# A change to a kernel

A Trainium2 kernel in Tile. Each change is traced through the code before it is run; then its result is given, and at the end why.

## The inputs

From the reference program:

~~~python
kernel_name = 'mk_cond_resid_d4_seqx_r4_9c0c0f'
~~~

The reference program's inputs, by name, type and shape:

~~~text
x: float32 [32, 64, 512]
itok_B_1_198: int32 [32]
itok_B_0_3: int32 [32]
itok_B_0_6: int32 [32]
itok_Bx257_0_4111: int32 [32, 257]
itok_B_37_3939: int32 [32]
L0_cond_weights: float32 [200, 64, 64]
L1_cond_W_base: float32 [512, 512]
L1_cond_Wt: float32 [512, 512]
L1_cond_A: float32 [4, 16, 512]
L1_cond_B_w: float32 [4, 512, 16]
L1_cond_Wp: float32 [512, 512]
L1_cond_scaling: float32 [4]
L2_cond_W: float32 [512, 512]
L2_cond_A: float32 [8, 16, 512]
L2_cond_Bm: float32 [8, 512, 16]
L2_cond_scalings: float32 [8]
L3_cond_Wq: float32 [512, 512]
L3_cond_Wk: float32 [256, 512]
L3_cond_Wv: float32 [256, 512]
L3_cond_Wo: float32 [512, 512]
L3_cond_q_norm_scale: float32 [64]
L3_cond_k_norm_scale: float32 [64]
L3_cond_k_blocks: float32 [4112, 4, 16, 64]
L3_cond_v_blocks: float32 [4112, 4, 16, 64]
~~~

## The kernel

This version passes the check below. Parts that the changes do not touch are left out, as marked.

~~~python
from contextlib import ExitStack
import concourse.bass as bass
import concourse.tile as tile
from concourse import mybir
from concourse._compat import with_exitstack
from concourse.masks import make_identity
F32 = mybir.dt.float32
I32 = mybir.dt.int32
AF = mybir.ActivationFunctionType
ALU = mybir.AluOpType
AX = mybir.AxisListType
PSUM = bass.MemoryType.PSUM
DRAM = bass.MemoryType.DRAM
B, T, D = 32, 64, 512
P = 128
NT = B * T // P
NC = D // P
H, G, HD = 8, 4, 64
BLOCK, NBLK, WINDOW = 16, 257, 256
WBLK = 21
WPOS = WBLK * BLOCK
KC = WPOS // 3
ENT = 5
E1, R1, E2, R2 = 4, 16, 8, 16
KV1, KVB = 3, 8
SCALE = 256.0**-0.5
EPS = 1e-6
# ... lines 28 to 33 left out
def cond_resid_kernel(
# ... lines 35 to 53 left out
    wqT: bass.AP,
    wkvT: bass.AP,
    woT: bass.AP,
    qns: bass.AP,
    kns: bass.AP,
    cache: bass.AP,
    invf: bass.AP,
    out: bass.AP,
):
    nc = tc.nc
    ctx.enter_context(
# ... lines 65 to 69 left out
    first.enter_context(
        tc.manual_schedule(engines={mybir.EngineType.DVE, mybir.EngineType.Activation})
    )
    const = ctx.enter_context(tc.tile_pool(name="const", bufs=1))
    wts = ctx.enter_context(tc.tile_pool(name="wts", bufs=1))
    keep = ctx.enter_context(tc.tile_pool(name="keep", bufs=1))
    dram = ctx.enter_context(tc.tile_pool(name="dram", bufs=1, space=DRAM))
    phase = ExitStack()
    lin = phase.enter_context(tc.tile_pool(name="lin", bufs=1))
# ... lines 79 to 84 stand in the diff
    def bank(name):
# ... lines 86 to 92 stand in the diff
    w0g = [lin.tile([P, PER, HD], F32, name=f"w0g{n}") for n in range(NG)]
    wds = [lin.tile([P, PER, P], F32, name=f"wd{n}") for n in range(2)]
    wq_s = wts.tile([P, NC, D], F32, name="wq_s")
    wkv_s = wts.tile([P, NC, D], F32, tag="kvo", name="wkv_s")
    prep_stack = ExitStack()
    prep = prep_stack.enter_context(tc.tile_pool(name="prep", bufs=1))
    NF = HD // 2
    ang = prep.tile([P, NT, NF], F32, name="ang")
    turns = prep.tile([P, NT * NF], F32, name="turns")
    red = prep.tile([P, NT * NF], F32, name="red")
    wbT_s = prep.tile([P, NC, D], F32, name="wbT_s")
    wb_s = prep.tile([P, NC, D], F32, name="wb_s")
    w2_s = prep.tile([P, NC, D], F32, name="w2_s")
    a2_s = prep.tile([P, NC, P], F32, name="a2_s")
    a1_s = prep.tile([P, NC, 2, N1], F32, name="a1_s")
    wt_s = prep.tile([P, NC, D], F32, name="wt_s")
# ... lines 109 to 115 stand in the diff
    def load_x(i):
        x0s[i] = xs.tile([P, D], F32, tag="x0", name=f"x0_{i}", bufs=6)
        nc.sync.dma_start(x0s[i], x[i * P : (i + 1) * P, :])
    part_i = const.tile([P, 1], I32, name="part_i")
    nc.gpsimd.iota(part_i, [[0, 1]], base=0, channel_multiplier=1)
    def part(op, by, name):
        ti = const.tile([P, 1], I32, name=name + "_i")
        nc.vector.tensor_scalar(ti, part_i, by, None, op0=op)
        tf = const.tile([P, 1], F32, name=name)
        nc.vector.tensor_copy(tf, ti)
        return tf
    t_p = part(ALU.bitwise_and, T - 1, "t_p")
# ... lines 128 to 144 stand in the diff
    adapters = []
    for name, idx, scal, ne in (("m_l1", idx1, scal1, E1), ("m_l2", idx2, scal2, E2)):
        ii = prep.tile([P, B], I32, name=name + "_i")
        nc.sync.dma_start(ii, idx.partition_broadcast(P))
        sb = prep.tile([P, ne], F32, name=name + "_s")
        nc.sync.dma_start(sb, scal.partition_broadcast(P))
        adapters.append((name, ne, ii, sb))
    for i in range(4):
        load_x(i)
    ident = const.tile([P, P], F32, name="ident")
    make_identity(nc, ident)
    for wd in wds:
# ... lines 157 to 166 stand in the diff
    def product_T(f, w, name):
        pt = bank(name)
# ... lines 169 to 179 stand in the diff
    for ic in range(NC):
        for k in range(NC):
            nc.tensor.transpose(
                turned_w[k][:, ic * P : (ic + 1) * P], wbT_s[:, ic, k * P : (k + 1) * P], ident
            )
    for k in range(NC):
# ... lines 186 to 197 stand in the diff
    for h in range(2):
        rows = slice(h * T, (h + 1) * T)
        mine = cond_f.rearrange("p (i h) -> p h i", h=2)[rows, h, :]
        nc.vector.tensor_scalar(
            wrow[rows, :], mine, float(T), t_p[rows, :], op0=ALU.mult, op1=ALU.add
        )
    def gather_w0(j):
        for n in range(PER):
            i = j * PER + n
            nc.gpsimd.indirect_dma_start(
                out=w0g[j][:, n, :],
                out_offset=None,
# ... lines 210 to 245 stand in the diff
        nc.vector.tensor_scalar(p1, p1, 4, None, op0=ALU.arith_shift_right)
        ws = const.tile([n, ki.shape[1]], F32, name=name + "_ws")
        nc.vector.tensor_scalar(ws, p1, -float(BLOCK), 0.0, op0=ALU.add, op1=ALU.max)
        nc.vector.tensor_scalar(ws, ws, float(NBLK - WBLK), None, op0=ALU.min)
        s0i = const.tile([n, ki.shape[1]], I32, name=name + "_s0i")
        nc.vector.tensor_scalar(s0i, ki, 4, None, op0=ALU.arith_shift_right)
# ... lines 252 to 272 stand in the diff
            want[:, w : w + 1],
            tab_f,
            op0=ALU.is_equal,
# ... lines 276 to 281 stand in the diff
    b_sel = {}
    m2T = prep.tile([P, D], F32, name="m2T")
    c12T = prep.tile([P, P], F32, name="c12T")
# ... lines 285 to 292 stand in the diff
                lhsT=wb_s[:, k, ic * P : (ic + 1) * P],
                rhs=w2_s[:, k, :],
                start=k == 0,
                stop=k == NC - 1,
# ... lines 297 to 302 stand in the diff
            for k in range(NC):
                nc.tensor.matmul(
                    pt[:, ic * n : (ic + 1) * n],
                    lhsT=w[:, k, ic * P : (ic + 1) * P],
                    rhs=f[:, k, :],
                    start=k == 0,
# ... lines 309 to 342 stand in the diff
    nc.vector.tensor_scalar(
        at_i, part_i, 4, E1 - 1, op0=ALU.logical_shift_right, op1=ALU.bitwise_and
    )
    e1_p = const.tile([P, 1], F32, name="e1_p")
    nc.vector.tensor_copy(e1_p, at_i)
    masks, index_f = [], []
    for (name, ne, ii, sb), ep in zip(adapters, (e1_p, e_p)):
        fi = prep.tile([P, B], F32, name=name + "_f")
        nc.vector.tensor_copy(fi, ii)
        index_f.append(fi)
        sx = prep.tile([P, ne], F32, name=name + "_x")
        sp = prep.tile([P, 1], F32, name=name + "_p")
        nc.vector.scalar_tensor_tensor(
# ... lines 356 to 359 left out
            op0=ALU.is_equal,
            op1=ALU.mult,
            accum_out=sp,
        )
        m = prep.tile([P, B], F32, name=name)
        nc.vector.tensor_scalar(m, fi, ep, sp, op0=ALU.is_equal, op1=ALU.mult)
        masks.append(m)
    pick1 = prep.tile([P, B, R1], F32, name="pick1")
    pick2 = prep.tile([P, B, R1], F32, name="pick2")
    for pick, m, n in ((pick2, masks[1], P), (pick1, masks[0], N1)):
        nc.vector.tensor_tensor(
            pick[:n],
            m[:n, :].unsqueeze(2).to_broadcast([n, B, R1]),
# ... lines 373 to 414 stand in the diff
        pos.unsqueeze(2).to_broadcast([P, NT, NF]),
        iv.unsqueeze(1).to_broadcast([P, NT, NF]),
        op=ALU.mult,
    )
    angf = ang.rearrange("p i f -> p (i f)")
    def turns_of(quarter):
        nc.vector.tensor_scalar(turns, angf, 1.0 / TWO_PI, quarter, op0=ALU.mult, op1=ALU.add)
        nc.vector.tensor_scalar(turns, turns, ROUND, None, op0=ALU.add)
        nc.vector.tensor_scalar(turns, turns, -ROUND, None, op0=ALU.add)
    def within_half(quarter):
        last = angf
        for part_of in (PI_1, PI_2, PI_3):
            nc.vector.scalar_tensor_tensor(
                red, turns, -part_of, last, op0=ALU.mult, op1=ALU.add
            )
            last = red
# ... lines 431 to 462 stand in the diff
        for c in chunks:
            nc.tensor.matmul(
                picked[c, 1],
                lhsT=m2T[:, c * P : (c + 1) * P],
                rhs=pick2.rearrange("p b r -> p (b r)"),
# ... lines 468 to 470 left out
        for c in chunks:
            for n in range(2):
                rows = slice(n * N1, (n + 1) * N1)
                nc.tensor.matmul(
                    picked[c, n],
                    lhsT=m1T[rows, c * P : (c + 1) * P],
                    rhs=pick1[rows].rearrange("p b r -> p (b r)"),
                    start=n == 0,
                    stop=True,
                )
# ... lines 481 to 486 stand in the diff
    )
    l_p = const.tile([P, 1], F32, name="l_p")
    nc.vector.tensor_copy(l_p, l_i)
    mine_e = const.tile([P, B], F32, name="mine_e")
    nc.vector.tensor_scalar(index_f[1], index_f[1], float(E1), None, op0=ALU.add)
    nc.vector.tensor_tensor(mine_e, index_f[1], index_f[0], op=ALU.subtract)
    nc.vector.scalar_tensor_tensor(
        mine_e, mine_e, l_p, index_f[0], op0=ALU.mult, op1=ALU.add
    )
    brow = const.tile([P, SETS], I32, name="brow")
    for q in range(Q):
        rows = slice(q * 2 * R1, (q + 1) * 2 * R1)
        nc.vector.tensor_scalar(
            brow[rows, :],
            mine_e.rearrange("p (s q) -> p q s", q=Q)[rows, q, :],
            float(R1),
            off_p[rows, :],
            op0=ALU.mult,
            op1=ALU.add,
        )
    own = const.tile([P, Q], F32, name="own")
    nc.vector.tensor_scalar(own, io_e[:, :Q], q_p, None, op0=ALU.is_equal)
    zs = {}
    def gather_ranked(j):
        b_sel[j] = xs.tile([P, 2, D], F32, tag="b_sel", name=f"b_sel_{j}")
        for n in range(2 * j, 2 * j + 2):
            nc.gpsimd.indirect_dma_start(
                out=b_sel[j][:, n % 2, :],
                out_offset=None,
                in_=ranked,
                in_offset=bass.IndirectOffsetOnAxis(ap=brow[:, n : n + 1], axis=0),
            )
    HT = GT // 2
# ... lines 520 to 541 stand in the diff
        zs[j] = z
    def layers12(j):
        into = x3p.tile([P, NC, GT], F32, name=f"x3T_{j}")
        pls = [bank(f"x3_{j}_{o}") for o in range(NC)]
        for o, pl in enumerate(pls):
            for c in range(NC):
                nc.tensor.matmul(
                    pl,
                    lhsT=mm_s[:, c, o * P : (o + 1) * P],
                    rhs=xTs[j][:, c, :],
# ... lines 552 to 554 left out
        for o, pl in enumerate(pls):
            for n in range(2):
                to = slice(n * HT, (n + 1) * HT)
                nc.tensor.matmul(
                    pl[:, to],
                    lhsT=b_sel[j][:, n, o * P : (o + 1) * P],
                    rhs=zs[j][:, to],
# ... lines 562 to 564 left out
            nc.scalar.copy(into[:, o, :], pl)
        xTs[j] = into
    for i in range(6, 10):
        load_x(i)
    layer0(1)
# ... lines 570 to 576 stand in the diff
    for n, (src, factor) in enumerate(((qns, -SCALE), (kns, 1.0))):
        g = prep.tile([P, HD], F32, name=f"g{n}")
        nc.sync.dma_start(g, src.partition_broadcast(P))
        nc.vector.tensor_scalar(g, g, 1.0, factor * HD**0.5, op0=ALU.add, op1=ALU.mult)
# ... lines 581 to 586 stand in the diff
    nc.vector.tensor_scalar(ent_t, ent_t, off_p[:KC, :], None, op0=ALU.add)
    lim = const.tile([KC, B], F32, name="lim")
    nc.vector.tensor_scalar(
        lim, kv_f[:KC, :], -1.0, float(NBLK * BLOCK), op0=ALU.mult, op1=ALU.add
    )
    nc.vector.tensor_scalar(lim, lim, float(T), None, op0=ALU.min)
    ent_ok = prep.tile([KC, B, ENT], F32, name="ent_ok")
    nc.vector.tensor_tensor(
        ent_ok, ent_t, lim.unsqueeze(2).to_broadcast([KC, B, ENT]), op=ALU.is_lt
    )
    tf = ent_t.rearrange("p b j -> p (b j)")
    of = ent_ok.rearrange("p b j -> p (b j)")
    nc.vector.scalar_tensor_tensor(of, tf, 0.0, of, op0=ALU.is_ge, op1=ALU.mult)
# ... lines 600 to 612 stand in the diff
    work_stack = ExitStack()
    work = far_side(work_stack, "work", 2)
    NOWN = 3 * B // NT
    def find_owners(i):
        m = work.tile([KC, NOWN, B * ENT], F32, tag="m", name=f"m_{i}", bufs=1)
        for n in range(NOWN):
            at = i * NOWN + n
            nc.vector.scalar_tensor_tensor(
                m[:, n, :],
                ent_blk,
                blk[:, at : at + 1],
                ent_tok,
                op0=ALU.is_equal,
                op1=ALU.mult,
            )
        nc.vector.tensor_reduce(owner[:, i * NOWN : (i + 1) * NOWN], m, axis=AX.X, op=ALU.max)
    tabs = {}
    def tables(j):
        for n in (1, 0):
            for i in range(j * PER, (j + 1) * PER):
                tabs[i, n] = qw.tile([P, 2, 2, NF], F32, tag=f"t{n}", name=f"t{n}_{i}", bufs=8)
                nc.vector.tensor_tensor(
                    tabs[i, n],
                    gains[:, n],
                    trig[:, :, i, :].unsqueeze(2).to_broadcast([P, 2, 2, NF]),
# ... lines 638 to 644 stand in the diff
        for part_of in turning(*args):
            part_of()
    def turning(pool, src, nh, tab, dst, name):
        a = dst.rearrange("p (h d) -> p h d", d=HD)
        s3 = src.rearrange("p (h d) -> p h d", d=HD)
        r = pool.tile([P, nh, HD], F32, tag=f"rb{nh}", name=name, bufs=1)
        def cosines():
            nc.vector.tensor_tensor(
                a,
                s3,
                tab[:, 0].rearrange("p s f -> p (s f)").unsqueeze(1).to_broadcast([P, nh, HD]),
                op=ALU.mult,
            )
        def sines():
            for s in range(2):
                to = slice(s * NF, (s + 1) * NF)
                of = slice((1 - s) * NF, (2 - s) * NF)
                nc.vector.tensor_tensor(
                    r[:, :, to],
                    s3[:, :, of],
                    tab[:, 1, s, :].unsqueeze(1).to_broadcast([P, nh, NF]),
                    op=ALU.mult,
                )
        def both_of():
            nc.vector.tensor_tensor(a, a, r, op=ALU.add)
        return cosines, sines, both_of
# ... lines 671 to 682 left out
    def keys_values(i, ssum):
# ... lines 684 to 691 left out
        nc.scalar.copy(nk[:, GW:], pkv[:, GW:])
        turned_by(work, pkv[:, :GW], G, tabs[i, 1], nk[:, :GW], f"kb_{i}")
    def put_keys(i):
        nc.sync.dma_start(newkv[i * P : (i + 1) * P, :], nks[i])
    def raw_queries(i, pq):
        for c in range(NC):
            nc.tensor.matmul(
                pq, lhsT=tokens(i, c), rhs=wq_s[:, c, :], start=c == 0, stop=c == NC - 1
            )
        qr = qrs[i] = qw.tile([P, D], F32, tag="qr", name=f"qr_{i}", bufs=4)
        nc.scalar.activation(qr, pq, AF.Square)
    def queries(i, pq, ssum):
        raw_queries(i, pq)
        sums(qrs[i], ssum)
        turned_by(qw, pq, H, tabs[i, 0], qrs[i], f"qb_{i}")
    def sums_of(i, n, name):
        return qw.tile([P, n], F32, tag=f"ss{n}", name=f"{name}_{i}", bufs=3)
    def turn_queries(i, pt):
        pt = pt.rearrange("p (c t) -> p c t", c=NC)
        for c in range(NC):
            nc.tensor.transpose(pt[:, c, :], qrs[i][:, c * P : (c + 1) * P], ident)
        qTs[i] = keepq.tile([P, 2, 2, 2, T], F32, tag="qT", name=f"qT_{i}", bufs=NT - PER)
        for gp in range(2):
            nc.scalar.copy(
# ... lines 716 to 741 stand in the diff
        ss = sums_of(i, G + H, "ss")
        keys_values(i, ss[:, :G])
        queries(i, bank(f"pq_{i}"), ss[:, G:])
        if i - 2 in qrs and i - 2 not in qTs:
            turn_back(i - 2)
        rooted(ss)
        scaled(nks[i][:, :GW], ss[:, :G], G)
        scaled(qrs[i], ss[:, G:], H)
        gather_some(stores)
# ... lines 751 to 800 stand in the diff
    def pool_of(name, bufs, **more):
        return ctx.enter_context(tc.tile_pool(name=name, bufs=bufs, reuse_waits="tile", **more))
    kvp2 = pool_of("kvp2", KVB - KV1)
    def load_old(b):
        pool = kvp if b % KVB < KV1 else kvp2
# ... lines 806 to 813 stand in the diff
        if i == 11:
            turn_back(9)
        if i == 12:
            turn_back(10)
# ... lines 818 to 825 stand in the diff
    def new_rows(b):
        rows = [new_row[:, c * B + b : c * B + b + 1] for c in range(3)]
        if b < KVB:
            now = const.tile([KC, 3], I32, name=f"now_{b}")
            nc.vector.tensor_copy(now, new_row.rearrange("k (c b) -> k b c", c=3)[:, b, :])
            rows = [now[:, c : c + 1] for c in range(3)]
        for c in range(3):
            nc.gpsimd.indirect_dma_start(
                out=kvts[b][:, c, :],
                out_offset=None,
                in_=newkv,
                in_offset=bass.IndirectOffsetOnAxis(ap=rows[c], axis=0),
                bounds_check=B * T - 1,
                oob_is_err=False,
            )
    def last_queries(i, pq):
        ss = sums_of(i, H, "qss")
        queries(i, pq, ss)
        rooted(ss)
        scaled(qrs[i], ss, H)
    last_queries(11, bank("pq_11"))
    new_rows(0)
    last_queries(12, bank("pq_12"))
# ... lines 849 to 855 left out
    att = pool_of("att", 2)
    ps_s = pool_of("ps_s", 3, space=PSUM)
    ps_t = pool_of("ps_t", 3, space=PSUM)
    ps_v = pool_of("ps_v", 1, space=PSUM)
    ps_f = pool_of("ps_f", 1, space=PSUM)
# ... lines 861 to 863 left out
        nc.scalar.activation(far, dist, AF.Square, bias=ncent[:, b : b + 1])
# ... lines 865 to 873 left out
        pk = ps_t.tile([P, 512], F32, tag="tr", name=f"pk_{b}_{gp}")
# ... lines 875 to 881 left out
    def scores_of(b, gp):
        pss, both = [], []
        tot = att.tile([P, 2], F32, tag="tot", name=f"tot_{b}_{gp}", bufs=4)
        for g2 in range(2):
            rows = slice(g2 * HD, (g2 + 1) * HD)
# ... lines 887 to 921 left out
            pp = ps_t.tile([P, 512], F32, tag="tr", name=f"pp_{b}_{gp}_{g2}")
# ... lines 923 to 949 left out
    def project(i):
# ... lines 951 to 968 left out
        y = att.tile([P, D], F32, tag="y", name=f"y_{i}", bufs=2)
        nc.scalar.copy(y, pf)
# ... lines 971 to 974 left out
    for n in range(-5, N + 3):
        if n == 8:
            first.close()
        if 0 <= n + 10 < N and steps[n + 10][1] == 0 and steps[n + 10][0] >= KV1:
            new_rows(steps[n + 10][0])
        if 0 <= n + 5 < N:
# ... lines 981 to 987 stand in the diff
            values_of(*steps[n - 1], pTs.pop(n - 1))
        if n % 4 == 1 and 0 <= (n - 5) // 4 < NT:
            project((n - 5) // 4)
        if 0 <= n + 2 < N:
            ss[n + 2] = finish(*ss[n + 2])
# ... lines 993 to 997 left out
            mask_in(steps[n + 4][0])
        if n == -5:
            last_queries(14, ps_v.tile([P, D], F32, tag="o", name="pq_14"))
            nc.scalar.activation(seen, seen, AF.Exp)
# ... lines 1002 to 1016 stand in the diff
    def flat(v, *shape):
        return np.ascontiguousarray(v).reshape(shape)
    wq = a["L3_cond_Wq"].reshape(2, 2, 2, HD, D).transpose(0, 2, 1, 3, 4).reshape(D, D)
    wo = a["L3_cond_Wo"].reshape(D, 2, 2, 2, HD).transpose(1, 3, 2, 4, 0)
    cache = np.stack([a["L3_cond_k_blocks"], a["L3_cond_v_blocks"]], axis=2)
    return {
        "x": flat(a["x"], B * T, D),
        "cond": a["itok_B_1_198"],
        "idx1": a["itok_B_0_3"],
        "idx2": a["itok_B_0_6"],
        "table": a["itok_Bx257_0_4111"],
        "kvlen": a["itok_B_37_3939"],
        "w0": flat(a["L0_cond_weights"], -1, HD),
        "wbT": flat(a["L1_cond_W_base"].T, D, D),
        "wt": a["L1_cond_Wt"],
        "a1T": flat(a["L1_cond_A"].transpose(2, 0, 1), D, E1 * R1),
        "b1": flat(a["L1_cond_B_w"].transpose(1, 0, 2), D, E1 * R1),
        "wpT": flat(a["L1_cond_Wp"].T, D, D),
        "scal1": a["L1_cond_scaling"],
        "w2T": flat(a["L2_cond_W"].T, D, D),
        "a2T": flat(a["L2_cond_A"].transpose(2, 0, 1), D, E2 * R2),
        "b2": flat(a["L2_cond_Bm"].transpose(0, 2, 1), E2 * R2, D),
        "scal2": a["L2_cond_scalings"],
        "wqT": flat(wq.T, D, D),
# ... lines 1041 to 1066 left out
~~~

## The check

Each version is built for the chip and then run in the instruction-level simulator with its race detector on. The run must end, and the outputs must be finite and agree with the reference within bounds. A version can fail by a data race, a semaphore race, a deadlock, NaN or inf, wrong values, a read of memory that it has not written, or a refusal by the build. The simulator fills memory that was never written with NaN and refuses most reads of bytes that still belong to an earlier tile. Tile gives a tile its slot at its first write; tiles of one tag take their slots in the order in which the code first writes them, while other ready work may be reordered; a deadlock over slots is found when the kernel is built.

## Change 1, to the kernel above

~~~diff
--- before.py
+++ after.py
@@ -79,6 +79,10 @@
     xs = phase.enter_context(tc.tile_pool(name="xs", bufs=2))
     ps_stack = ExitStack()
     ps_mm = ps_stack.enter_context(tc.tile_pool(name="ps_mm", bufs=8, space=PSUM))
+    def far_side(stack, name, bufs):
+        pool = tc.tile_pool(name=name, bufs=bufs, side="right", reuse_waits="tile")
+        return stack.enter_context(pool)
+    kvp = far_side(ctx, "kvp", KV1)
     newkv = dram.tile([B * T, 2 * G * HD], F32, name="newkv")
     windows = {b: dram.tile([KC, 6 * G * HD], F32, name=f"window{b}") for b in range(KV1, B)}
     ranked = dram.tile([E1 * R1 + E2 * R2, D], F32, name="ranked")
@@ -86,7 +90,7 @@
         return ps_mm.tile([P, 512], F32, tag="mm", name=name)
     cond_i = const.tile([P, B], I32, name="cond_i")
     kv_i = const.tile([P, B], I32, name="kv_i")
-    kvc_i = const.tile([B, 1], I32, name="kvc_i")
+    kvq_i = const.tile([P, 1], I32, name="kvq_i")
     N1 = E1 * R1
     NG, GT = 4, 512
     PER = GT // P
@@ -109,7 +113,7 @@
     b1_s = prep.tile([P, NC, N1], F32, name="b1_s")
     wp_s = prep.tile([P, NC, D], F32, name="wp_s")
     iv = prep.tile([P, HD // 2], F32, name="iv")
-    tab_i = prep.tile([B, NBLK], I32, name="tab_i")
+    tab_i = prep.tile([P, NBLK], I32, name="tab_i")
     x0s = {}
     def load_rows(t, src, eng):
         eng.dma_start(t, src.rearrange("(c p) n -> p c n", p=P))
@@ -128,17 +132,24 @@
     off_p = part(ALU.bitwise_and, BLOCK - 1, "off_p")
     e_p = part(ALU.logical_shift_right, 4, "e_p")
     q_p = part(ALU.logical_shift_right, 5, "q_p")
-    nc.sync.dma_start(cond_i, cond.partition_broadcast(P))
-    nc.sync.dma_start(a1_s[:, :, 0, :], a1T.rearrange("(p c) n -> p c n", c=NC))
-    for w_s, w, form in ((wt_s, wt, "(p c) n -> c p n"), (wbT_s, wbT, 0), (w2_s, w2T, 0)):
-        w = w.rearrange(form or "(c p) n -> c p n", p=P)
+    eps_t = const.tile([P, 1], F32, name="eps_t")
+    nc.vector.memset(eps_t, EPS * HD)
+    seen = const.tile([P, 1], F32, name="seen")
+    def load_quarters(w_s, w):
         for c in range(NC):
             eng = nc.scalar if c % 2 else nc.sync
-            eng.dma_start(w_s[:, c, :], w[c])
-    nc.sync.dma_start(kvc_i, kvlen.unsqueeze(1))
-    nc.sync.dma_start(tab_i, table)
+            eng.dma_start(w_s[:, c, :], w[c * P : (c + 1) * P, :])
+    nc.sync.dma_start(cond_i, cond.partition_broadcast(P))
+    load_quarters(wbT_s, wbT)
+    for q in range(4):
+        nc.scalar.dma_start(kvq_i[q * B : (q + 1) * B, :], kvlen.unsqueeze(1))
+    for q in range(4):
+        nc.scalar.dma_start(tab_i[q * B : (q + 1) * B, :], table)
+    nc.scalar.copy(seen, eps_t)
+    load_quarters(w2_s, w2T)
     nc.sync.dma_start(kv_i, kvlen.partition_broadcast(P))
-    for w_s, w in ((b1_s, b1), (wp_s, wpT)):
+    nc.sync.dma_start(a1_s[:, :, 0, :], a1T.rearrange("(p c) n -> p c n", c=NC))
+    for w_s, w in ((wt_s, wt), (b1_s, b1), (wp_s, wpT)):
         nc.sync.dma_start(w_s, w.rearrange("(p c) n -> p c n", c=NC))
     load_rows(a2_s, a2T, nc.sync)
     nc.sync.dma_start(iv, invf.partition_broadcast(P))
@@ -157,10 +168,6 @@
         nc.gpsimd.memset(wd, 0.0)
     ones = const.tile([P, P], F32, name="ones")
     nc.vector.memset(ones, 1.0)
-    eps_t = const.tile([P, 1], F32, name="eps_t")
-    nc.vector.memset(eps_t, EPS * HD)
-    seen = const.tile([P, 1], F32, name="seen")
-    nc.scalar.copy(seen, eps_t)
     def keep_given(w, c):
         diag = w[:, c, c * P : (c + 1) * P]
         nc.vector.tensor_tensor(diag, diag, ident, op=ALU.add)
@@ -169,11 +176,6 @@
         for k in range(NC):
             nc.tensor.matmul(pt, lhsT=f(k), rhs=w[:, k, :], start=k == 0, stop=k == NC - 1)
         return pt
-    m1T = prep.tile([P, D], F32, name="m1T")
-    nc.vector.tensor_copy(a1_s[:, :, 1, :], a1_s[:, :, 0, :])
-    nc.vector.tensor_copy(
-        m1T, product_T(lambda k: a1_s[:, k].rearrange("p n r -> p (n r)"), wt_s, "pa1")
-    )
     for c in range(NC):
         keep_given(wbT_s, c)
     turned_w = [bank(f"pw_{k}") for k in range(NC)]
@@ -186,12 +188,6 @@
         copy = nc.scalar.copy if k % 2 else nc.vector.tensor_copy
         copy(wb_s[:, k, :], turned_w[k])
         keep_given(w2_s, k)
-    def iota_f(shape, pattern, base, mult, name, pool=prep):
-        t = pool.tile(shape, F32, name=name)
-        nc.gpsimd.iota(
-            t, pattern, base=base, channel_multiplier=mult, allow_small_or_imprecise_dtypes=True
-        )
-        return t
     cond_f = const.tile([P, B], F32, name="cond_f")
     nc.vector.tensor_copy(cond_f, cond_i)
     wrow = const.tile([P, NT], I32, name="wrow")
@@ -210,36 +206,32 @@
                 in_=w0,
                 in_offset=bass.IndirectOffsetOnAxis(ap=wrow[:, i : i + 1], axis=0),
             )
+    WQ = WBLK // 3
+    def iota_f(shape, pattern, base, mult, name, pool=prep):
+        t = pool.tile(shape, F32, name=name)
+        nc.gpsimd.iota(
+            t, pattern, base=base, channel_multiplier=mult, allow_small_or_imprecise_dtypes=True
+        )
+        return t
     dist = iota_f([P, WPOS], [[-1, WPOS]], 0, 0, "dist", const)
     io_e = iota_f([P, R1], [[1, R1]], 0, 0, "io_e")
-    io_slot = iota_f([B, NBLK], [[1, NBLK]], 0, 0, "io_slot")
-    io_w = iota_f([B, WBLK + ENT], [[1, WBLK + ENT]], 0, 0, "io_w")
+    io_slot = iota_f([P, NBLK], [[1, NBLK]], 0, 0, "io_slot")
+    io_w = iota_f([P, WQ], [[1, WQ]], -WQ, 0, "io_w")
     ent_t = iota_f([KC, B, ENT], [[0, B], [BLOCK, ENT]], 0, 0, "ent_t")
     ent_base = iota_f([KC, B, ENT], [[T, B], [0, ENT]], 1, 0, "ent_base")
-    sel = prep.tile([WBLK, WPOS], F32, name="sel")
+    sel = prep.tile([WQ, KC], F32, name="sel")
     nc.gpsimd.memset(sel, 1.0)
     nc.gpsimd.affine_select(
-        sel, sel, [[1, WPOS]], ALU.is_ge, 0.0, base=0, channel_multiplier=-BLOCK
+        sel, sel, [[1, KC]], ALU.is_ge, 0.0, base=0, channel_multiplier=-BLOCK
     )
     nc.gpsimd.affine_select(
-        sel, sel, [[-1, WPOS]], ALU.is_ge, 0.0, base=BLOCK - 1, channel_multiplier=BLOCK
-    )
-    gather_w0(0)
+        sel, sel, [[-1, KC]], ALU.is_ge, 0.0, base=BLOCK - 1, channel_multiplier=BLOCK
+    )
+    for j in range(NG):
+        gather_w0(j)
     for i in range(4, 6):
         load_x(i)
     nc.sync.dma_start(ranked[N1:, :], b2)
-    load_rows(wkv_s, wkvT, nc.sync)
-    load_rows(wq_s, wqT, nc.sync)
-    for j in range(1, NG):
-        gather_w0(j)
-    kv_f = const.tile([P, B], F32, name="kv_f")
-    nc.vector.tensor_copy(kv_f, kv_i)
-    pos = const.tile([P, NT], F32, name="pos")
-    for h in range(2):
-        rows = slice(h * T, (h + 1) * T)
-        mine = kv_f.rearrange("p (i h) -> p h i", h=2)[rows, h, :]
-        nc.vector.tensor_scalar(pos[rows, :], mine, t_p[rows, :], None, op0=ALU.add)
-    nc.vector.tensor_scalar(dist, dist, t_p, None, op0=ALU.add)
     def blocks_of(ki, n, name):
         p1 = const.tile([n, ki.shape[1]], I32, name=name + "_p1")
         nc.vector.tensor_scalar(p1, ki, 1, None, op0=ALU.add)
@@ -252,21 +244,20 @@
         s0 = const.tile([n, ki.shape[1]], F32, name=name + "_s0")
         nc.vector.tensor_copy(s0, s0i)
         return ws, s0
-    ws, s0 = blocks_of(kv_i, P, "row")
-    kvmod = const.tile([P, B], F32, name="kvmod")
-    nc.vector.scalar_tensor_tensor(kvmod, s0, -float(BLOCK), kv_f, op0=ALU.mult, op1=ALU.add)
-    ncent = const.tile([P, B], F32, name="ncent")
-    nc.vector.scalar_tensor_tensor(ncent, ws, -float(BLOCK), kv_f, op0=ALU.mult, op1=ALU.add)
-    nc.vector.tensor_scalar(ncent, ncent, -(WINDOW - 1) / 2.0, None, op0=ALU.add)
-    wsc, s0c = blocks_of(kvc_i, B, "col")
-    tab_f = prep.tile([B, NBLK], F32, name="tab_f")
+    wsc, s0c = blocks_of(kvq_i, P, "col")
+    tab_f = prep.tile([P, NBLK], F32, name="tab_f")
     nc.vector.tensor_copy(tab_f, tab_i)
-    want = prep.tile([B, WBLK + ENT], F32, name="want")
-    nc.vector.tensor_scalar(want[:, :WBLK], io_w[:, :WBLK], wsc, None, op0=ALU.add)
-    nc.vector.tensor_scalar(want[:, WBLK:], io_w[:, :ENT], s0c, None, op0=ALU.add)
-    win = prep.tile([B, WBLK + ENT], F32, name="win")
-    hit = prep.tile([B, NBLK], F32, name="hit")
-    for w in range(WBLK + ENT):
+    first_q = const.tile([P, 1], F32, name="first_q")
+    nc.vector.tensor_scalar(first_q, q_p, 0.0, None, op0=ALU.is_equal)
+    origin = const.tile([P, 1], F32, name="origin")
+    nc.vector.scalar_tensor_tensor(origin, s0c, float(WQ), wsc, op0=ALU.add, op1=ALU.subtract)
+    nc.vector.scalar_tensor_tensor(origin, origin, first_q, wsc, op0=ALU.mult, op1=ALU.add)
+    nc.vector.scalar_tensor_tensor(origin, q_p, float(WQ), origin, op0=ALU.mult, op1=ALU.add)
+    want = prep.tile([P, WQ], F32, name="want")
+    nc.vector.tensor_scalar(want, io_w, origin, None, op0=ALU.add)
+    win = prep.tile([P, WQ], F32, name="win")
+    hit = prep.tile([P, NBLK], F32, name="hit")
+    for w in range(WQ):
         nc.vector.scalar_tensor_tensor(
             hit,
             io_slot,
@@ -276,6 +267,20 @@
             op1=ALU.mult,
             accum_out=win[:, w : w + 1],
         )
+    kv_f = const.tile([P, B], F32, name="kv_f")
+    nc.vector.tensor_copy(kv_f, kv_i)
+    pos = const.tile([P, NT], F32, name="pos")
+    for h in range(2):
+        rows = slice(h * T, (h + 1) * T)
+        mine = kv_f.rearrange("p (i h) -> p h i", h=2)[rows, h, :]
+        nc.vector.tensor_scalar(pos[rows, :], mine, t_p[rows, :], None, op0=ALU.add)
+    nc.vector.tensor_scalar(dist, dist, t_p, None, op0=ALU.add)
+    ws, s0 = blocks_of(kv_i, P, "row")
+    kvmod = const.tile([P, B], F32, name="kvmod")
+    nc.vector.scalar_tensor_tensor(kvmod, s0, -float(BLOCK), kv_f, op0=ALU.mult, op1=ALU.add)
+    ncent = const.tile([P, B], F32, name="ncent")
+    nc.vector.scalar_tensor_tensor(ncent, ws, -float(BLOCK), kv_f, op0=ALU.mult, op1=ALU.add)
+    nc.vector.tensor_scalar(ncent, ncent, -(WINDOW - 1) / 2.0, None, op0=ALU.add)
     mm_s = lin.tile([P, NC, D], F32, name="mm_s")
     SETS, Q = B // 4, 4
     a_sel = lin.tile([P, NC, B, 2, R1], F32, name="a_sel")
@@ -285,8 +290,22 @@
     p1 = prep.tile([N1, D], F32, name="p1")
     pbT = prep.tile([P, NC, N1], F32, name="pbT")
     nc.vector.memset(c12T, 0.0)
+    winT = prep.tile([WQ, P], F32, name="winT")
+    entd = prep.tile([B, B, ENT], F32, name="entd")
+    def turn_win():
+        pw = bank("pw")
+        nc.tensor.transpose(pw[:WQ, :P], win, ident)
+        nc.vector.tensor_copy(winT, pw[:WQ, :P])
+        nc.vector.tensor_tensor(
+            entd,
+            ident[:B, :B].unsqueeze(2).to_broadcast([B, B, ENT]),
+            win[:B, :ENT].unsqueeze(1).to_broadcast([B, B, ENT]),
+            op=ALU.mult,
+        )
     pms = [bank(f"pm_{ic}") for ic in range(NC)]
     for k in range(NC):
+        if k == NC - 1:
+            turn_win()
         for ic in range(NC):
             nc.tensor.matmul(
                 pms[ic],
@@ -297,6 +316,45 @@
             )
     for ic in range(NC):
         nc.scalar.copy(mm_s[:, ic, :], pms[ic])
+    pb = bank("pb")
+    nc.tensor.matmul(pb[:KC, : 3 * B], lhsT=sel, rhs=winT[:, B:], start=True, stop=True)
+    nc.tensor.matmul(
+        pb[:KC, 3 * B : 3 * B + B * ENT],
+        lhsT=ones[:B, :KC],
+        rhs=entd.rearrange("b c j -> b (c j)"),
+        start=True,
+        stop=True,
+    )
+    blk = const.tile([KC, 3 * B], F32, name="blk")
+    nc.vector.tensor_copy(blk, pb[:KC, : 3 * B])
+    old_row = const.tile([KC, 3 * B], I32, name="old_row")
+    nc.vector.tensor_scalar(
+        old_row, blk, float(BLOCK), off_p[:KC, :], op0=ALU.mult, op1=ALU.add
+    )
+    ent_blk = const.tile([KC, B * ENT], F32, name="ent_blk")
+    nc.vector.tensor_copy(ent_blk, pb[:KC, 3 * B : 3 * B + B * ENT])
+    kvts = {}
+    def gather_old(b):
+        t = kvp.tile([KC, 3, 2 * G * HD], F32, tag="kvt", name=f"old_{b}")
+        rows = const.tile([KC, 3], I32, name=f"at_{b}")
+        nc.vector.tensor_copy(rows, old_row.rearrange("k (c b) -> k b c", c=3)[:, b, :])
+        for c in range(3):
+            nc.gpsimd.indirect_dma_start(
+                out=t[:, c, :],
+                out_offset=None,
+                in_=cache,
+                in_offset=bass.IndirectOffsetOnAxis(ap=rows[:, c : c + 1], axis=0),
+            )
+        if b < KV1:
+            kvts[b] = t
+        else:
+            nc.sync.dma_start(windows[b], t.rearrange("k c n -> k (c n)"))
+    old = list(range(B))[::-1]
+    def gather_some(n):
+        for _ in range(n):
+            if old:
+                gather_old(old.pop(0))
+    gather_some(1)
     def product(w, f, n, name):
         pt = bank(name)
         for ic in range(NC):
@@ -309,34 +367,6 @@
                     stop=k == NC - 1,
                 )
         return pt[:, : NC * n].rearrange("p (c n) -> p c n", c=NC)
-    nc.scalar.copy(pbT, product(wp_s, b1_s, N1, "pb1"))
-    nc.scalar.copy(m2T, product_T(lambda k: a2_s[:, k, :], wb_s, "pa2"))
-    xTs = {}
-    def weights0(j):
-        wd = wds[j % 2]
-        for h in range(2):
-            half = slice(h * T, (h + 1) * T)
-            nc.vector.tensor_tensor(
-                wd[half, :, half],
-                w0g[j][half, :, :],
-                ident[half, half].unsqueeze(1).to_broadcast([T, PER, T]),
-                op=ALU.add,
-            )
-    def layer0(j):
-        wd = wds[j % 2]
-        t = xs.tile([P, NC, GT], F32, tag="xT", name=f"x1T_{j}", bufs=2)
-        for c in range(NC):
-            p0 = bank(f"p0_{j}_{c}")
-            for n in range(PER):
-                nc.tensor.matmul(
-                    p0[:, n * P : (n + 1) * P],
-                    lhsT=x0s[j * PER + n][:, c * P : (c + 1) * P],
-                    rhs=wd[:, n, :],
-                    start=True,
-                    stop=True,
-                )
-            nc.scalar.copy(t[:, c, :], p0)
-        xTs[j] = t
     same_r = const.tile([P, R1], F32, name="same_r")
     nc.vector.tensor_scalar(same_r, io_e, off_p, None, op0=ALU.is_equal)
     at_i = const.tile([P, 1], I32, name="at_i")
@@ -373,42 +403,45 @@
             same_r[:n, :].unsqueeze(1).to_broadcast([n, B, R1]),
             op=ALU.mult,
         )
+    m1T = prep.tile([P, D], F32, name="m1T")
+    nc.vector.tensor_copy(a1_s[:, :, 1, :], a1_s[:, :, 0, :])
+    nc.vector.tensor_copy(
+        m1T, product_T(lambda k: a1_s[:, k].rearrange("p n r -> p (n r)"), wt_s, "pa1")
+    )
+    nc.scalar.copy(pbT, product(wp_s, b1_s, N1, "pb1"))
+    nc.scalar.copy(m2T, product_T(lambda k: a2_s[:, k, :], wb_s, "pa2"))
+    xTs = {}
+    def weights0(j):
+        wd = wds[j % 2]
+        for h in range(2):
+            half = slice(h * T, (h + 1) * T)
+            nc.vector.tensor_tensor(
+                wd[half, :, half],
+                w0g[j][half, :, :],
+                ident[half, half].unsqueeze(1).to_broadcast([T, PER, T]),
+                op=ALU.add,
+            )
+    def layer0(j):
+        wd = wds[j % 2]
+        t = xs.tile([P, NC, GT], F32, tag="xT", name=f"x1T_{j}", bufs=2)
+        for c in range(NC):
+            p0 = bank(f"p0_{j}_{c}")
+            for n in range(PER):
+                nc.tensor.matmul(
+                    p0[:, n * P : (n + 1) * P],
+                    lhsT=x0s[j * PER + n][:, c * P : (c + 1) * P],
+                    rhs=wd[:, n, :],
+                    start=True,
+                    stop=True,
+                )
+            nc.scalar.copy(t[:, c, :], p0)
+        xTs[j] = t
+    gather_some(1)
+    load_rows(wkv_s, wkvT, nc.sync)
+    load_rows(wq_s, wqT, nc.sync)
     weights0(0)
     weights0(1)
-    pc = bank("pc")
-    for k in range(NC):
-        nc.tensor.matmul(
-            pc[:, :N1], lhsT=a2_s[:, k, :], rhs=pbT[:, k, :], start=k == 0, stop=k == NC - 1
-        )
-    nc.scalar.copy(c12T[:, N1:], pc[:, :N1])
-    pp1 = bank("pp1")
-    for k in range(NC):
-        nc.tensor.matmul(
-            pp1[:N1, :], lhsT=pbT[:, k, :], rhs=w2_s[:, k, :], start=k == 0, stop=k == NC - 1
-        )
-    nc.scalar.copy(p1, pp1[:N1, :])
-    nc.sync.dma_start(ranked[:N1, :], p1)
-    pw = bank("pw")
-    nc.tensor.transpose(pw[:WBLK, :B], win[:, :WBLK], ident[:B, :B])
-    winT = prep.tile([WBLK, B], F32, name="winT")
-    nc.vector.tensor_copy(winT, pw[:WBLK, :B])
-    entd = prep.tile([B, B, ENT], F32, name="entd")
-    nc.vector.tensor_tensor(
-        entd,
-        ident[:B, :B].unsqueeze(2).to_broadcast([B, B, ENT]),
-        win[:, WBLK:].unsqueeze(1).to_broadcast([B, B, ENT]),
-        op=ALU.mult,
-    )
-    p12 = bank("p12")
-    nc.tensor.matmul(
-        p12, lhsT=c12T, rhs=pick2.rearrange("p b r -> p (b r)"), start=True, stop=True
-    )
-    nc.vector.tensor_tensor(
-        pick1[N1:],
-        p12[N1:, :].rearrange("p (b r) -> p b r", r=R1),
-        masks[0][N1:, :].unsqueeze(2).to_broadcast([N1, B, R1]),
-        op=ALU.mult,
-    )
+    gather_some(1)
     trig = keep.tile([P, 2, NT, NF], F32, name="trig")
     nc.vector.tensor_tensor(
         ang,
@@ -431,32 +464,33 @@
         nc.vector.tensor_scalar(red, red, quarter * TWO_PI, PI_MAX, op0=ALU.add, op1=ALU.min)
         nc.vector.tensor_scalar(red, red, -PI_MAX, None, op0=ALU.max)
     turns_of(0.25)
+    within_half(0.25)
+    gather_some(1)
+    pc = bank("pc")
+    for k in range(NC):
+        nc.tensor.matmul(
+            pc[:, :N1], lhsT=a2_s[:, k, :], rhs=pbT[:, k, :], start=k == 0, stop=k == NC - 1
+        )
+    nc.scalar.copy(c12T[:, N1:], pc[:, :N1])
+    pp1 = bank("pp1")
+    for k in range(NC):
+        nc.tensor.matmul(
+            pp1[:N1, :], lhsT=pbT[:, k, :], rhs=w2_s[:, k, :], start=k == 0, stop=k == NC - 1
+        )
+    nc.scalar.copy(p1, pp1[:N1, :])
+    nc.sync.dma_start(ranked[:N1, :], p1)
+    p12 = bank("p12")
+    nc.tensor.matmul(
+        p12, lhsT=c12T, rhs=pick2.rearrange("p b r -> p (b r)"), start=True, stop=True
+    )
+    nc.vector.tensor_tensor(
+        pick1[N1:],
+        p12[N1:, :].rearrange("p (b r) -> p b r", r=R1),
+        masks[0][N1:, :].unsqueeze(2).to_broadcast([N1, B, R1]),
+        op=ALU.mult,
+    )
+    gather_some(1)
     layer0(0)
-    pe = bank("pe")
-    nc.tensor.matmul(
-        pe[:KC, : B * ENT],
-        lhsT=ones[:B, :KC],
-        rhs=entd.rearrange("b c j -> b (c j)"),
-        start=True,
-        stop=True,
-    )
-    pb = bank("pb")
-    for c in range(3):
-        nc.tensor.matmul(
-            pb[:KC, c * B : (c + 1) * B],
-            lhsT=sel[:, c * KC : (c + 1) * KC],
-            rhs=winT,
-            start=True,
-            stop=True,
-        )
-    ent_blk = const.tile([KC, B * ENT], F32, name="ent_blk")
-    nc.vector.tensor_copy(ent_blk, pe[:KC, : B * ENT])
-    blk = const.tile([KC, 3 * B], F32, name="blk")
-    nc.vector.tensor_copy(blk, pb[:KC, : 3 * B])
-    old_row = const.tile([KC, 3 * B], I32, name="old_row")
-    nc.vector.tensor_scalar(
-        old_row, blk, float(BLOCK), off_p[:KC, :], op0=ALU.mult, op1=ALU.add
-    )
     for half in range(2):
         chunks = range(2 * half, 2 * half + 2)
         picked = {(c, n): bank(f"psel_{c}_{n}") for c in chunks for n in range(2)}
@@ -481,6 +515,7 @@
         for c in chunks:
             for n, copy in enumerate((nc.scalar.copy, nc.vector.tensor_copy)):
                 copy(a_sel[:, c, :, n, :], picked[c, n].rearrange("p (b r) -> p b r", r=R1))
+        gather_some(1)
     l_i = const.tile([P, 1], I32, name="l_i")
     nc.vector.tensor_scalar(
         l_i, part_i, 4, 1, op0=ALU.logical_shift_right, op1=ALU.bitwise_and
@@ -520,22 +555,21 @@
     def ranks(j):
         pz = bank(f"z_{j}")
         for n in range(2):
-            to = slice(n * HT, (n + 1) * HT)
-            b0 = (2 * j + n) * Q
             for c in range(NC):
-                nc.tensor.matmul(
-                    pz[:, to],
-                    lhsT=a_sel[:, c, b0 : b0 + Q].rearrange("p q l r -> p (q l r)"),
-                    rhs=xTs[j][:, c, to],
-                    start=c == 0,
-                    stop=c == NC - 1,
-                )
+                for q in range(Q):
+                    b = n * Q + q
+                    nc.tensor.matmul(
+                        pz[q * 2 * R1 : (q + 1) * 2 * R1, n * T : (n + 1) * T],
+                        lhsT=a_sel[:, c, j * 2 * Q + b].rearrange("p l r -> p (l r)"),
+                        rhs=xTs[j][:, c, b * T : (b + 1) * T],
+                        start=c == 0,
+                        stop=c == NC - 1,
+                    )
         z = xs.tile([P, GT], F32, tag="z", name=f"zs_{j}", bufs=2)
         for n in range(2):
-            to = slice(n * HT, (n + 1) * HT)
             nc.vector.tensor_tensor(
-                z[:, to].rearrange("p (b t) -> p b t", t=T),
-                pz[:, to].rearrange("p (b t) -> p b t", t=T),
+                z[:, n * HT : (n + 1) * HT].rearrange("p (b t) -> p b t", t=T),
+                pz[:, n * T : (n + 1) * T].unsqueeze(1).to_broadcast([P, Q, T]),
                 own.unsqueeze(2).to_broadcast([P, Q, T]),
                 op=ALU.mult,
             )
@@ -570,7 +604,7 @@
     for n, quarter in enumerate((0.25, 0.0)):
         if n:
             turns_of(quarter)
-        within_half(quarter)
+            within_half(quarter)
         nc.scalar.activation(trig[:, n].rearrange("p i f -> p (i f)"), red, AF.Sin)
     ranks(0)
     gains = const.tile([P, 2, 2, 2, NF], F32, name="gains")
@@ -581,6 +615,8 @@
         nc.vector.tensor_copy(gains[:, n, 0], g.rearrange("p (s f) -> p s f", s=2))
         nc.vector.tensor_scalar(gains[:, n, 1, 0], g[:, NF:], -1.0, None, op0=ALU.mult)
         nc.vector.tensor_copy(gains[:, n, 1, 1], g[:, :NF])
+    gather_ranked(0)
+    gather_some(1)
     nc.vector.tensor_tensor(
         ent_t, ent_t, kvmod[:KC, :].unsqueeze(2).to_broadcast([KC, B, ENT]), op=ALU.subtract
     )
@@ -600,13 +636,11 @@
     nc.vector.tensor_tensor(ent_t, ent_t, ent_base, op=ALU.add)
     ent_tok = const.tile([KC, B * ENT], F32, name="ent_tok")
     nc.vector.tensor_tensor(ent_tok, tf, of, op=ALU.mult)
+    gather_some(1)
+    gather_ranked(1)
     owner = const.tile([KC, 3 * B], F32, name="owner")
     new_row = const.tile([KC, 3 * B], I32, name="new_row")
     prep_stack.close()
-    def far_side(stack, name, bufs):
-        pool = tc.tile_pool(name=name, bufs=bufs, side="right", reuse_waits="tile")
-        return stack.enter_context(pool)
-    kvp = far_side(ctx, "kvp", KV1)
     x3p = far_side(ctx, "x3p", 1)
     keepq = far_side(ctx, "keepq", 1)
     qw = far_side(ctx, "qw", 2)
@@ -638,7 +672,7 @@
                     op=ALU.mult,
                 )
     GW = G * HD
-    kvts, qTs, qrs, nks = {}, {}, {}, {}
+    qTs, qrs, nks = {}, {}, {}
     def tokens(i, c):
         return xTs[i // PER][:, c, (i % PER) * P : (i % PER + 1) * P]
     def turned_by(*args):
@@ -716,26 +750,6 @@
                 qTs[i][:, gp].rearrange("p b h t -> p h b t"),
                 pt[:, 2 * gp : 2 * gp + 2, :].rearrange("p h (b t) -> p h b t", b=2),
             )
-    def gather_old(b):
-        t = kvp.tile([KC, 3, 2 * G * HD], F32, tag="kvt", name=f"old_{b}")
-        for c in range(3):
-            nc.gpsimd.indirect_dma_start(
-                out=t[:, c, :],
-                out_offset=None,
-                in_=cache,
-                in_offset=bass.IndirectOffsetOnAxis(
-                    ap=old_row[:, c * B + b : c * B + b + 1], axis=0
-                ),
-            )
-        if b < KV1:
-            kvts[b] = t
-        else:
-            nc.sync.dma_start(windows[b], t.rearrange("k c n -> k (c n)"))
-    old = list(range(B))[::-1]
-    def gather_some(n):
-        for _ in range(n):
-            if old:
-                gather_old(old.pop(0))
     def turn_back(i):
         turn_queries(i, bank(f"qT_ps_{i}"))
     def both(i, stores):
@@ -751,50 +765,54 @@
         put_keys(i)
     for i in range(10, 14):
         load_x(i)
-    gather_ranked(0)
-    gather_some(2)
-    gather_ranked(1)
-    gather_some(1)
-    gather_some(4)
-    gather_ranked(2)
     layers12(0)
     tables(0)
+    gather_some(1)
     for i in range(3):
         find_owners(i)
+    gather_some(1)
     ranks(1)
     weights0(2)
     weights0(3)
+    gather_some(1)
+    gather_ranked(2)
     tables(1)
     for i in range(3, 6):
         find_owners(i)
+    gather_some(1)
     layers12(1)
     both(0, 1)
     gather_ranked(3)
     both(1, 1)
     both(2, 1)
-    both(3, 2)
+    both(3, 1)
     layer0(2)
     for i in range(14, 16):
         load_x(i)
-    both(4, 2)
+    both(4, 1)
     both(5, 1)
     both(6, 1)
-    both(7, 2)
-    gather_some(B)
+    both(7, 1)
     ranks(2)
     turn_back(6)
     for i in range(6, 11):
         find_owners(i)
+        if i % 2:
+            gather_some(1)
     layer0(3)
     layers12(2)
     turn_back(7)
     ranks(3)
     for i in range(11, 16):
         find_owners(i)
+        if i % 2:
+            gather_some(1)
     none = const.tile([KC, 3 * B], F32, name="none")
     nc.vector.tensor_scalar(none, owner, 0.0, 2.0 * B * T, op0=ALU.is_equal, op1=ALU.mult)
     nc.vector.scalar_tensor_tensor(new_row, owner, -1.0, none, op0=ALU.add, op1=ALU.add)
+    gather_some(1)
     tables(2)
+    gather_some(1)
     tables(3)
     layers12(3)
     phase.close()
@@ -806,8 +824,10 @@
         kvts[b] = pool.tile([KC, 3, 2 * G * HD], F32, tag="kvt", name=f"kvt_{b}")
         nc.sync.dma_start(kvts[b].rearrange("k c n -> k (c n)"), windows[b])
     for i in range(8, 11):
-        both(i, 0)
-    load_old(KV1)
+        load_old(i - 8 + KV1)
+        both(i, 2 if i == 8 else B)
+    for i in (6, 7):
+        load_old(i)
     for i in range(11, NT):
         ss = sums_of(i, G, "kss")
         keys_values(i, ss)
@@ -818,8 +838,6 @@
         rooted(ss)
         scaled(nks[i][:, :GW], ss, G)
         put_keys(i)
-        if i != NT - 2:
-            load_old(i - 7 if i < NT - 2 else KVB - 1)
     work_stack.close()
     wo_s = wts.tile([P, NC, D], F32, tag="kvo", name="wo_s")
     load_rows(wo_s, woT, nc.sync)
@@ -981,7 +999,7 @@
             keys_of(*steps[n + 5])
         if n in (3, 7, 11, 15):
             i = NT - PER + n // 4
-            turn_queries(i, ps_t.tile([P, D], F32, tag="tr", name=f"qT_ps_{i}"))
+            turn_queries(i, ps_f.tile([P, D], F32, tag="f", name=f"qT_ps_{i}"))
         if 0 <= n < N:
             pTs[n] = turned(*steps[n], ss.pop(n))
         if 0 <= n - 1 < N:
@@ -1002,15 +1020,17 @@
         if n == -4:
             pq = ps_f.tile([P, D], F32, tag="f", name="pq_15")
             raw_queries(NT - 1, pq)
+            raw = att.tile([P, D], F32, tag="raw", name="raw_15", bufs=1)
+            nc.scalar.copy(raw, pq)
         if n == 0:
             rstd = sums_of(NT - 1, H, "qss")
             sums(qrs[NT - 1], rstd)
             nc.vector.tensor_scalar(rstd, rstd, EPS * HD, None, op0=ALU.add)
             nc.gpsimd.tensor_tensor(rstd, rstd, minus_half, op=ALU.pow)
-            parts = turning(qw, pq, H, tabs[NT - 1, 0], qrs[NT - 1], "qb_15")
-        if 1 <= n <= 3:
-            parts[n - 1]()
-        if n == 7:
+            parts = turning(qw, raw, H, tabs[NT - 1, 0], qrs[NT - 1], "qb_15")
+        if n in (5, 6, 9):
+            parts[(5, 6, 9).index(n)]()
+        if n == 13:
             scaled(qrs[NT - 1], rstd, H)
 def _laid_out(a):
     import numpy as np
~~~

### Trace

1. Hunks in order.
- Pools: `kvp` (3 slots) opens early on the right side.
- `kvc_i` becomes `kvq_i` [128,1]; `tab_i` becomes [128,257].
- Loads: `load_quarters` is new, `eps_t` and `seen` move; `wt_s` is loaded with rows `(p c)`.
- `m1T` moves down.
- `io_w`, `sel`, `want`, `win` and `winT` are sized by `WQ = 7`.
- `turn_win`: bank `pw`, tile `entd`. Bank `pb` now holds both products.
- `gather_old` and `gather_some` move up, with new tiles `at_b`.
- `weights0`, `layer0`, `pc`, `pp1`, `p12` and `within_half(0.25)` are reordered.
- `ranks`: 32-row outputs in bank `z_j`.
- `gather_some` calls are spread out; `gather_some(B)` is removed.
- `load_old` calls move.
- Late: `turn_queries` uses tag `f`; new tile `raw`; the turning of queries 15 is spread out.

2. Loads. Does `wt_s` still match `a1_s`? Both use `(p c) n -> p c n`, so slice k of each holds rows 4p+k, and `product_T` contracts matching rows. `wbT_s` and `w2_s` keep rows c*128+p. The four DMAs for `kvq_i` and the four for `tab_i` cover partitions 0-31, 32-63, 64-95 and 96-127, so no partition is left unwritten. `eps_t` is set on VectorE before `seen` copies it.

3. Block arithmetic. `io_w` holds -7..-1. In quarter 0, `first_q`=1 and origin = (s0+7-ws)+ws+0 = s0+7, so `want` = s0+w for w 0..6. In quarter 1, `first_q`=0, origin = ws+7, `want` = ws+w. In quarter 3, origin = ws+21, `want` = ws+14+w. The three window quarters cover 21 blocks, and the first five columns of quarter 0 are the entries. In quarter 0, s0 is at most 3939>>4 = 246, so 252 stays inside 257 slots.

4. `turn_win`. The transpose of `win` [128,7] gives [7,128]. `winT[:, B:]` is [7,96], with column (q-1)*32+b. `sel` is [7,112], one where k//16 = w. Thus `pb[k, c*32+b]` is block c*7+k//16, which is the block of position c*112+k. Since 112 is a multiple of 16, `off_p[:KC]` still fits. `entd` uses `win[:32,:5]`. In `pb`, columns 0-95 finish before the second matmul starts columns 96-255. That second start clears bits and no data (the Trainium skill, "PSUM — Partial Sum Buffer"), and the first group adds nothing afterwards.

5. Banks there. Four `turned_w` banks plus four `pms` fill eight. `pw` is first written at k=3 and needs a `turned_w` bank, whose copies are earlier in code than any `pms` matmul. `win` is computed on VectorE before `turn_win`, so TensorE's wait for it has a way to end.

6. `ranks`. For n=0, c=0, q=0..3 the outputs start at partitions 0, 32, 64 and 96, each 32 rows by 64 columns. Do the four open groups clear one another? Bits are cleared per bank and quadrant, and each group has its own quadrant. n=1 (columns 64-127) begins only after n=0 has run c=3. For j=3, n=1, q=3 the index is 24+7 = 31, the last of `a_sel`. `own` keeps only column block q on rows of q, and `pz[:, n*T:(n+1)*T]` holds exactly batch n*4+q there. The values equal the former ones.

7. Space with `kvp` beside `prep`. `kvp` is 3*6144 = 18 KiB, `lin` 32, `xs` 40, `wts` 16, `keep` 4, `prep` about 72, `const` about 11: near 193 KiB of about 208. The margin exceeds 5 KiB. The late total with `raw` cannot be formed, as parts of `att` are left out.

8. `within_half(0.25)` writes `red` early; the `Sin` activation for n=0 reads it before `turns_of(0.0)` and the second `within_half` overwrite it. `pick1[N1:]` is written after `p12` and before the half loop reads it. `ranked[:N1]` is stored before `gather_ranked(0)`.

9. Window copies. `old` is 31..0, so gather number n handles b = 32-n. For b >= 3 it also stores `windows[b]`. The removed `gather_some(B)` used to finish all of them. Are all stores written before their loads? The calls count as follows.
- After `old_row`: 1.
- Around the weight loads: 2, 3.
- After `within_half(0.25)`: 4; after `p12`: 5.
- Half loop: 6, 7.
- Near `gather_ranked(0)`: 8; after `ent_tok`: 9.
- After `tables(0)`: 10; after owners 0-2: 11; after `weights0(3)`: 12; after owners 3-5: 13.
- `both(0,1)` to `both(3,1)`: 14-17; `both(4,1)` to `both(7,1)`: 18-21.
- Owners 6-10, odd i (7, 9): 22, 23; owners 11-15 (11, 13, 15): 24-26.
- After `new_row`: 27; after `tables(2)`: 28.

Gather 28 handles b = 4. The remaining ones are 3, 2, 1, 0.

10. Now the loop `for i in range(8, 11)`. At i=8 the first line is `load_old(i - 8 + KV1)`, that is `load_old(3)`. It issues `nc.sync.dma_start(kvts[b]..., windows[b])` on `windows[3]`. The only writer of `windows[3]` is the store inside `gather_old(3)`, which is gather 29 and runs in the following `both(8, 2)`. At i=9 `load_old(4)` reads a window stored by gather 28, which is in order; `both(9, B)` then does 1 and 0.

11. Can anything else write `windows[3]` first? It is a DRAM tile created by the dict comprehension, with no initial fill, and `gather_old` is its only printed writer. Could an unprinted call raise the count? In the kernel before the change `gather_some` is defined after those left-out blocks, and its calls before `load_old` are all printed. Dependencies follow code order, so the later store would wait for the earlier read instead of feeding it. The read thus finds a tile with no written bytes on every schedule.

12. The late part, briefly. `raw` is copied from `pq` before `ps_f` passes on. The parts run at n=5, 6, 9 and `scaled` at n=13, before `turn_queries` of tile 15 at n=15. `b_sel` 2 and 3 are gathered after `layers12(0)` and `layers12(1)`. No second fault is found there.

13. Weighing. The arithmetic of the window split and of `ranks` closes. The certain fault is the load of `windows[3]` one gather too early: 28 gathers precede it and 29 are needed. The forecast is a read of never-written memory at `load_old(3)`. NaN in the attention of batch 3 would only be its consequence.

Verdict before the run: it reads memory that it has not written, or goes out of bounds (chance of passing: 4 in 100).

### Result

The version produced NaN or inf.

~~~text
NonfiniteError: window3_83 has 172032 nan elements, 100%
~~~

## Trying a fix

Step 10 found it: `window3_83` is `windows[3]`, and its 172032 nan elements are the whole 112 x 1536 tile, read before gather 29. Each load needs its store earlier in code; putting `both` before `load_old` supplies that without altering the spread of gathers.

~~~diff
--- before.py
+++ after.py
@@ -825,6 +825,6 @@
         nc.sync.dma_start(kvts[b].rearrange("k c n -> k (c n)"), windows[b])
     for i in range(8, 11):
+        both(i, 2 if i == 8 else B)
         load_old(i - 8 + KV1)
-        both(i, 2 if i == 8 else B)
     for i in (6, 7):
         load_old(i)
~~~

`both(8, 2)` now gathers batches 3 and 2, so `windows[3]` is stored before its load; `windows[4]` to `windows[7]` are stored earlier still. The loads use `kvp2`, whose five slots take batches 3 to 7, while `kvp` keeps 2, 1 and 0, so no slot wait closes a cycle. No tile is added and no space total changes. The remaining risk is a later fault that the early stop hid. Chance of passing: 88 in 100.

The patched version passed the check.

The run confirms that storing `windows[3]` in `both(8, 2)` before `load_old(3)` satisfies the check; the patched version was not run on a chip. It cures the fault. It gives up writing the loads of windows 3, 4 and 5 ahead of `both(8, 2)`, `both(9, B)` and `both(10, B)`, though only window 3 needed it. One more `gather_some(1)` before the loop would be another place to mend; that is untested.

## Why change 1 failed

The rule comes from the code: `gather_old(b)` is the only printed writer of `windows[b]` for b of 3 or more, so its store must be written before `load_old(b)`. In the kernel before the change, `gather_some(B)` emptied the list before any load. A chip would be harmed too: the load takes whatever DRAM held there, and the later store cannot feed it. That is settled by the code order (not run on a chip).

The trace in hindsight. The forecast was right about cause and place. Steps 9 and 10 decided it, and the recount agrees.

Step 13 is right about the event, a read of a window that no store has filled. Only the class in the verdict differs: it named a read of memory not written, while the check reported NaN or inf. The message finds the NaN in the window itself, so it does not contradict the sentence that NaN in the attention of batch 3 would be a consequence.

The result settles the doubt of step 11 about another writer or an initial fill, since no element of window 3 was finite. Step 7's `const` share is an estimate resting partly on left-out lines, and it leaves the late total with `raw` open. The patched version, which changes no tile, was built and passed, so the space sufficed. No second fault was named, and the passing run showed none.

To carry over. When calls that consume a work list are spread out and a final drain such as `gather_some(B)` is removed, number each call and check that the item's store is written before the first load of that item.
